# A change to a kernel

A Trainium2 kernel in raw Bass. Each change is traced through the code before it is run; then its result is given, and at the end why.

## The inputs

From the reference program:

~~~python
kernel_name = 'mk_conv_preact_d2_conv_nchw256_c097e9'
~~~

The reference program's inputs, by name, type and shape:

~~~text
x: float32 [4, 256, 64, 64]
L0_conv_cfc: float32 [256, 2]
L0_conv_theta_w: float32 [128, 256]
L0_conv_theta_b: float32 [128]
L0_conv_phi_w: float32 [128, 256]
L0_conv_phi_b: float32 [128]
L0_conv_g_w: float32 [128, 256]
L0_conv_g_b: float32 [128]
L0_conv_out_w: float32 [256, 128]
L0_conv_out_b: float32 [256]
L1_conv_w_qkv: float32 [768, 256]
L1_conv_w_out: float32 [256, 256]
L1_conv_b_out: float32 [256]
L1_conv_g: float32 [256]
~~~

## The kernel

This version passes the check below. Parts that the changes do not touch are left out, as marked.

~~~python
from contextlib import ExitStack
import concourse.bass as bass
from concourse import mybir
ALU = mybir.AluOpType
ACT = mybir.ActivationFunctionType
F32 = mybir.dt.float32
F32R = mybir.dt.float32r
AX = mybir.AxisListType
P = 128
N, C, L = 4, 256, 4096
KT = C // P
CH = C // 2
CK = 512
NCK = L // CK
QT = CK // P
NQ = 4
QW = L // NQ
JQ = QW // P
JT = L // P
GROUPS = 32
GC = C // GROUPS
STATS_AT=((1,1),(1,3))
PIECES = 4
EPS_GN = 1e-5
EPS_STD = 1e-5
EPS_LN = 1e-5
HEADS, DH = 8, 32
C_CFC0, C_CFC1, C_THB, C_PHB, C_GB, C_OUTB, C_BOUT, C_LNG = 0, 2, 4, 5, 6, 7, 9, 11
N_PAR = 13
def nonlocal_block(nc, x, par, wth, wph, wg, wout, x1):
    ctx = ExitStack()
    with ctx:
        def sb(name, shape, dt=F32):
            return ctx.enter_context(nc.sbuf_tensor(name, shape, dt))
        def sem(name):
            return ctx.enter_context(nc.semaphore(name))
# ... lines 37 to 55 left out
        pr = sb("pr", [P, N_PAR])
        ident = sb("ident", [P, P])
        ones = sb("ones", [P, P])
        grp = sb("grp", [P, P])
# ... lines 60 to 62 left out
        me = sb("me", [P, 2, KT])
# ... lines 64 to 70 left out
        psA = ctx.enter_context(nc.psum_tensor("psA", [P, 2, 2 * CK], F32))
        psT = ctx.enter_context(nc.psum_tensor("psT", [P, 3, CK], F32))
        psO = ctx.enter_context(nc.psum_tensor("psO", [P, CK], F32))
        w_loaded = sem("w_loaded")
# ... lines 75 to 79 left out
        consts = sem("consts")
        const_step = sem("const_step")
        gp_done = sem("gp_done")
        stats = sem("stats")
        step = sem("step")
# ... lines 85 to 112 left out
        A_BLOCK = QT * NQ + 2
        A_IMG = NCK + NCK * A_BLOCK + 2
        def a_idx(n, b, t, c):
            return n * A_IMG + NCK + b * A_BLOCK + t * NQ + c
        def a_tail(n, b):
            return n * A_IMG + NCK + (b + 1) * A_BLOCK + (QT * NQ if not isinstance(b, int) or b < NCK - 1 else 0)
        def read(uses):
            return uses + 2
        T_STAGE = JT + 1
        T_IMG = NCK * T_STAGE
        T_INV = JT
        assert T_STAGE % 3 == 0
        def t_base(n, b):
            return n * T_IMG + b * T_STAGE
        def used(uses):
            return uses + 3
        def turned(c):
            return psO[:, :] if c % 2 == 0 else psT[:, 1, :]
        def out_tile(k, has_th):
            return psA[:, 1, k * CK:(k + 1) * CK] if has_th else psA[:, k, 0:CK]
        def cell(par, t, q):
            return probs[:, (t * NQ + q) if par == 0 else (q * NQ + t), :]
# ... lines 135 to 137 left out
        @block.sync
        def _(sp):
            for i in range(PIECES):
                cols = slice(i * (L // PIECES), (i + 1) * (L // PIECES))
                sp.dma_start(xs[:, :, cols], x_v[0, :, :, cols]).then_inc(x_piece[i], 16)
            for dst, src in ((wth_s[:], wth.rearrange("(k p) o -> p k o", p=P)),
                             (wph_s[:], wph.rearrange("(k p) o -> p k o", p=P)),
                             (wg_s[:], wg.rearrange("(k p) o -> p k o", p=P)),
                             (wout_s[:], wout[:, :]), (pr[:], par[:, :])):
                sp.dma_start(dst, src).then_inc(w_loaded, 16)
            def stage(n, b, has_th):
                sp.wait_ge(res_free, 16 * (n * NCK + b + 1))
                sp.dma_start(res[:], x_v[n, :, :, bass.ds(b * CK, CK)]).then_inc(res_loaded, 16)
                if has_th:
                    sp.wait_ge(th_mm, n * NCK + b + 2)
                    sp.dma_start(sq[:], x_v[n, :, :, bass.ds((b + 2) * CK, CK)]).then_inc(sq_loaded, 16)
                sp.wait_ge(a_used, read(a_tail(n, b) + 2))
                sp.dma_start(x1_v[n, :, :, bass.ds(b * CK, CK)], res[:]).then_inc(res_free, 16)
            def load_x(n):
                for k in range(KT):
                    sp.dma_start(xs[:, k, :], x_v[n, :, k, :]).then_inc(x_loaded, 16)
            def image(n, last):
                sp.dma_start(sq[:], x_v[n, :, :, 0:CK]).then_inc(sq_loaded, 16)
                sp.wait_ge(th_mm, n * NCK + 1)
                sp.dma_start(sq[:], x_v[n, :, :, CK:2 * CK]).then_inc(sq_loaded, 16)
                sp.wait_ge(phi_mm, (n + 1) * NCK)
                if last:
                    sp.sem_inc(x_loaded, 16 * KT)
                else:
                    load_x(n + 1)
                with sp.Fori(0, (NCK - 2) // 2) as pair:
                    for e in range(2):
                        stage(n, pair * 2 + e, True)
                stage(n, NCK - 2, False)
                stage(n, NCK - 1, False)
            with sp.Fori(0, N - 1) as n:
                image(n, False)
            image(N - 1, True)
            sp.wait_ge(res_free, 16 * (N * NCK + 1))
        @block.gpsimd
        def _(pool):
            pool.memset(ident[:], 0.0).then_inc(const_step, 1)
            pool.memset(ones[:], 1.0).then_inc(consts, 1)
            pool.memset(tick[:, 0:1], 0.0).then_inc(res_free, 16)
            pool.memset(tick[:, 1:2], 0.0).then_inc(t_used, 3)
            pool.memset(tick[:, 2:3], 0.0).then_inc(a_used, 2)
            pool.memset(grp[:], 1.0 / GC).then_inc(const_step, 1)
            pool.wait_ge(const_step, 2)
            pool.affine_select(out=ident[:], in_=ident[:], compare_op=ALU.not_equal, fill=1.0, base=0,
                               pattern=[[-1, P]], channel_multiplier=1).then_inc(consts, 1)
            gv = grp[:].rearrange("p (a c) -> p a c", c=GC)
            pool.affine_select(out=gv, in_=gv, compare_op=ALU.is_ge, fill=0.0, base=0,
                               pattern=[[-GC, P // GC], [0, GC]], channel_multiplier=1).then_inc(const_step, 1)
            pool.wait_ge(const_step, 3)
            pool.affine_select(out=gv, in_=gv, compare_op=ALU.is_ge, fill=0.0, base=GC - 1,
                               pattern=[[GC, P // GC], [0, GC]], channel_multiplier=-1).then_inc(consts, 1)
            def carry(i):
                pool.tensor_tensor(tick[:, i:i + 1], ab[:, 0, 0:1], ab[:, 0, 0:1], ALU.add)
            def s_block(n, b):
                pool.wait_ge(sq_loaded, 16 * (n * NCK + b + 1))
                carry(0)
                for k in range(KT):
                    ins = pool.tensor_scalar(sq[:, k, :], sq[:, k, :], ab[:, 0, k:k + 1], ab[:, 1, k:k + 1],
                                             ALU.mult, ALU.add)
                ins.then_inc(sq_ready, 1)
            def stage(n, b, has_th):
                pool.wait_ge(res_loaded, 16 * (n * NCK + b + 1))
                carry(2)
                for k in range(KT):
                    ins = pool.tensor_scalar(res[:, k, :], res[:, k, :], ab[:, 2, k:k + 1], ab[:, 1, k:k + 1],
                                             ALU.mult, ALU.add)
                ins.then_inc(res_ready, 1)
                if has_th:
                    s_block(n, b + 2)
            with pool.Fori(0, N) as n:
                pool.wait_ge(ab_ready, n + 1)
                s_block(n, 0)
                s_block(n, 1)
                with pool.Fori(0, (NCK - 2) // 2) as pair:
                    for e in range(2):
                        stage(n, pair * 2 + e, True)
                stage(n, NCK - 2, False)
                stage(n, NCK - 1, False)
        @block.tensor
        def _(pe):
            pe.wait_ge(consts, 3)
            pe.wait_ge(w_loaded, 80)
            def three_pass(out, lh, ll, rh, rl, start, stop):
                pe.matmul(out, lh, rh, start=start, stop=False)
                pe.matmul(out, ll, rh, start=False, stop=False)
                return pe.matmul(out, lh, rl, start=False, stop=stop)
            def theta(n, b, out):
                pe.wait_ge(sq_ready, n * NCK + b + 1)
                for k in range(KT):
                    ins = pe.matmul(out, wth_s[:, k, :], sq[:, k, :], start=(k == 0), stop=(k == KT - 1))
                ins.then_inc(th_mm, 1)
            def scores(n, b, t, c):
                pe.wait_ge(a_used, read(a_idx(n, b, t, c) - 1))
                for h in range(2):
                    cols = slice(c * QW + h * CK, c * QW + (h + 1) * CK)
                    q = slice(t * P, (t + 1) * P)
                    ins = three_pass(psA[:, c % 2, h * CK:(h + 1) * CK], th_h[:, q], th_l[:, q],
                                     phi_h[:, cols], phi_l[:, cols], True, True)
                ins.then_inc(scored, 1)
            def turn(n, b, e, par, j):
                base = t_base(n, b)
                if j % JQ == 0:
                    pe.wait_ge(exped, (n * NCK + b + 1) * QT * NQ - NQ + j // JQ + 1)
                pe.wait_ge(t_used, used(base + j - 2))
                for t in range(QT):
                    ins = pe.transpose(psT[:, j % 3, t * P:(t + 1) * P],
                                       cell(par, t, j // JQ)[:, (j % JQ) * P:(j % JQ + 1) * P], ident[:])
                ins.then_inc(t_ready, 1)
            def weigh(n, b, j):
                pe.wait_ge(t_used, used(t_base(n, b) + j + 1))
                s = j % 4
                ins = three_pass(psO[:, :], gT_h[:, j, :], gT_l[:, j, :], pT_h[:, s, :], pT_l[:, s, :],
                                 j == 0, j == JT - 1)
                if j == JT - 1:
                    ins.then_inc(pv_done, 1)
            def group_means(n):
                pe.wait_ge(step, n * STEPS + 3)
                pe.matmul(psA[:, 0, 0:2 * KT], grp[:], me[:].rearrange("p a k -> p (a k)"),
                          start=True, stop=True).then_inc(gp_done, 1)
            def stage(n, b, e, par, has_a, has_th):
                base = t_base(n, b)
# ... lines 264 to 340 left out
        def _(act):
            def exp(n, b, par, t, c):
                if c == 0:
                    act.wait_ge(negmax, (n * NCK + b) * QT + t + 1)
                act.activation(cell(par, t, c), cell(par, t, c), ACT.Exp, bias=nm[:, t:t + 1],
                               accum_out=den[:, par, t, c:c + 1]).then_inc(exped, 1)
            def gate_root(n, i):
                src, dst, func, scale, at = ((3, 4, ACT.Sqrt, 1.0, R1), (7, 8, ACT.Sqrt, 1.0, R2),
                                             (9, 10, ACT.Exp, -1.0, R3))[i]
                act.wait_ge(step, n * STEPS + at)
                act.activation(sm[:, dst, :], sm[:, src, :], func, scale=scale).then_inc(root, 1)
            def s_chunk(c):
                cols = slice(c * CK, (c + 1) * CK)
                act.activation(xs[:, 0, cols], xs[:, 0, cols], ACT.Identity,
                               bias=ab[:, 1, 0:1], scale=ab[:, 0, 0:1]).then_inc(s0_ready, 1)
            def theta_h(n, b, src):
                act.wait_ge(th_mm, n * NCK + b + 1)
                act.activation(th_h[:], src, ACT.Identity,
                               bias=pr[:, C_THB:C_THB + 1]).then_inc(thh_ready, 1)
            def prob_h(n, b, e, j):
                act.wait_ge(t_ready, t_base(n, b) + j + 1)
                act.activation(pT_h[:, j % 4, :], psT[:, j % 3, :], ACT.Copy).then_inc(pTh_ready, 1)
            def stage(n, b, e, par, has_a, has_th):
# ... lines 364 to 385 left out
                if has_th:
                    theta_h(n, b + 2, psA[:, 0, 0:CK])
            act.wait_ge(w_loaded, 80)
            for i in range(3):
                gate_root(0, i)
# ... lines 391 to 393 left out
            with act.Fori(0, N) as n:
                for c in range(NCK + 1):
# ... lines 396 to 399 left out
                    if c < NCK:
                        act.wait_ge(g_mm, n * NCK + c + 1)
                        act.activation(probs[:, c % 2, 0:CK], psA[:, c % 2, CK:2 * CK], ACT.Identity,
                                       bias=pr[:, C_GB:C_GB + 1]).then_inc(g_copied, 1)
                        act.wait_ge(phi_mm, n * NCK + c + 1)
                        act.activation(phi_h[:, c * CK:(c + 1) * CK], psA[:, c % 2, 0:CK], ACT.Identity,
                                       bias=pr[:, C_PHB:C_PHB + 1]).then_inc(phih_ready, 1)
                    if c >= 1:
                        act.wait_ge(g_turned, n * NCK + c)
# ... lines 409 to 421 left out
        def _(dve):
            tt, ts_ = dve.tensor_tensor, dve.tensor_scalar
            mean, var = mv[:, :, 0], mv[:, :, 1]
            def channel_stats(c, k):
                return dve.bn_stats(bst[:, k, bass.ds(c, 1), :].rearrange("p a s -> p (a s)"),
                                    xs[:, k, bass.ds(c * CK, CK)])
            def chunk_stats(c):
                channel_stats(c, 0)
                channel_stats(c, 1).then_inc(stats, 1)
            def gate(n, part):
                first = (0, 3, R1, R2, R3)[part]
                count = [first]
                def link(ins):
                    count[0] += 1
                    ins.then_inc(step, 1)
                    dve.wait_ge(step, n * STEPS + count[0])
                if part == 0:
                    dve.wait_ge(stats, (n + 1) * NCK)
# ... lines 440 to 446 left out
                elif part == 1:
                    dve.wait_ge(gp_done, n + 1)
                    link(dve.tensor_copy(gs[:].rearrange("p a k -> p (a k)"), psA[:, 0, 0:2 * KT]))
                    link(tt(sm[:, 1, :], gs[:, 0, :], gs[:, 0, :], ALU.mult))
# ... lines 451 to 477 left out
            def s_chunk(c):
                cols = slice(c * CK, (c + 1) * CK)
                ts_(xs[:, 1, cols], xs[:, 1, cols], ab[:, 0, 1:2], ab[:, 1, 1:2],
                    ALU.mult, ALU.add).then_inc(s1_ready, 1)
            def evac(n, b, par, t, c):
                dve.wait_ge(scored, (n * NCK + b) * QT * NQ + t * NQ + c + 1)
                dve.tensor_scalar(cell(par, t, c), psA[:, c % 2, :], 1.0, None, ALU.mult, ALU.max,
                                  accum_out=mx[:, t, c:c + 1]).then_inc(a_used, 1)
            def neg_max(n, b, t):
                dve.wait_ge(a_used, read(a_idx(n, b, t, NQ)))
                dve.tensor_reduce(nm[:, t:t + 1], mx[:, t, :], AX.X, ALU.max, negate=True).then_inc(negmax, 1)
            def low(out, ps, bias, high):
                if bias is None:
                    return dve.tensor_tensor(out, ps, high.bitcast(F32), ALU.subtract)
                return dve.scalar_tensor_tensor(out=out, in0=ps, scalar=bias, in1=high.bitcast(F32),
                                                op0=ALU.add, op1=ALU.subtract)
            def theta_l(n, b, src, done, count):
                dve.wait_ge(thh_ready, n * NCK + b + 1)
                low(th_l[:], src, pr[:, C_THB:C_THB + 1], th_h[:]).then_inc(done, count)
            def prob_l(n, b, e, j):
                dve.wait_ge(pTh_ready, (n * NCK + b) * JT + j + 1)
                low(pT_l[:, j % 4, :], psT[:, j % 3, :], None, pT_h[:, j % 4, :]).then_inc(t_used, 1)
            def inverse_sums(n, b, par):
                dve.wait_ge(exped, (n * NCK + b + 1) * QT * NQ)
                dve.tensor_reduce(dsum[:, 0, :], den[:, par, :, :], AX.X, ALU.add).then_inc(sums, 1)
                dve.wait_ge(sums, (n * NCK + b) * 2 + 1)
                dve.reciprocal(dsum[:, 1, :], dsum[:, 0, :]).then_inc(sums, 1)
                dve.wait_ge(sums, (n * NCK + b) * 2 + 2)
                for t in range(QT):
                    ins = dve.tensor_scalar(dg[:, t, :], ident[:], dsum[:, 1, t:t + 1], None, ALU.mult)
                ins.then_inc(dg_ready, 1)
            def stage(n, b, e, par, has_a, has_th):
# ... lines 510 to 553 left out
                for k in range(KT):
# ... lines 555 to 559 left out
                    ins = dve.scalar_tensor_tensor(out=res[:, k, :], in0=out_tile(k, has_th),
                                                   scalar=pr[:, C_OUTB + k:C_OUTB + k + 1], in1=res[:, k, :],
                                                   op0=ALU.add, op1=ALU.add)
                    if k == 1 or not has_th:
                        ins.then_inc(a_used, 1)
            dve.wait_ge(consts, 3)
            for c in range(NCK):
                if c % (NCK // PIECES) == 0:
                    dve.wait_ge(x_piece[c // (NCK // PIECES)], 16)
                chunk_stats(c)
            dve.wait_ge(w_loaded, 80)
            for part in range(5):
                gate(0, part)
# ... lines 573 to 575 left out
            with dve.Fori(0, N) as n:
                for c in range(NCK + 1):
# ... lines 578 to 581 left out
                    if c < NCK:
                        dve.wait_ge(phih_ready, n * NCK + c + 1)
                        low(phi_l[:, c * CK:(c + 1) * CK], psA[:, c % 2, 0:CK], pr[:, C_PHB:C_PHB + 1],
                            phi_h[:, c * CK:(c + 1) * CK]).then_inc(a_used, 1)
                    if c >= 1:
                        dve.wait_ge(gTh_ready, n * NCK + c)
                        js = slice((c - 1) * QT, c * QT)
                        low(gT_l[:, js, :], turned(c - 1).rearrange("p (t q) -> p t q", t=QT), None,
                            gT_h[:, js, :]).then_inc(gTl_ready, 1)
                for t in range(QT):
# ... lines 592 to 602 left out
def linear_attention_block(nc, x1, par, wqkv, wout, y):
    ctx = ExitStack()
    with ctx:
        def sb(name, shape, dt=F32):
            return ctx.enter_context(nc.sbuf_tensor("l1_" + name, shape, dt))
        def sem(name):
            return ctx.enter_context(nc.semaphore("l1_" + name))
# ... lines 610 to 615 left out
        t_l = sb("t_l", [P, 2, KT, CK], F32R)
        wh = sb("wh", [P, KT, 3 * C], F32R)
        wl = sb("wl", [P, KT, 3 * C], F32R)
        wo = sb("wo", [P, KT, C])
        qs = sb("qs", [P, 2, 2, C])
        rq = sb("rq", [P, 2, 3, 2 * HEADS])
        kst = sb("kst", [P, KT, 2, NCK])
        kcol = sb("kcol", [P, 3, KT])
        cm = sb("cm", [P, KT, P])
        msum = sb("msum", [P, 2, KT])
        bc = sb("bc", [P, KT])
        pr = sb("pr", [P, N_PAR])
        ident = sb("ident", [P, P])
        omean = sb("omean", [P, P])
        grp = sb("grp", [P, P])
        tick = sb("tick", [P, 4])
        bst = sb("bst", [P, KT, NCK, 6])
        mv = sb("mv", [P, KT, 2])
        me = sb("me", [P, 2, KT])
        gs = sb("gs", [P, 2, KT])
        sm = sb("sm", [P, 6, KT])
        ab = sb("ab", [P, 2, KT])
        epsc = sb("epsc", [P, 1])
        wf = kraw[:, :, 0:3 * C]
        ke, kT = tf, qs[:].rearrange("p h t c -> p h (t c)")
        mTc = kraw[:, 0, 0:2 * C].rearrange("p (g o) -> p g o", g=KT)
# ... lines 642 to 649 left out
        ps = ctx.enter_context(nc.psum_tensor("l1_ps", [P, 8, CK], F32))
        w_loaded = sem("w_loaded")
        x_piece = [sem(f"x_piece{i}") for i in range(PIECES)]
        x_loaded = [sem("x_loaded0"), sem("x_loaded1")]
        y_stored = sem("y_stored")
        const_step = sem("const_step")
        consts = sem("consts")
        wh_ready = sem("wh_ready")
        wl_ready = sem("wl_ready")
        b_mean = sem("b_mean")
        bc_ready = sem("bc_ready")
        stats = sem("stats")
        step = sem("step")
        root = sem("root")
        gp_done = sem("gp_done")
        t_normed = sem("t_normed")
        th_ready = sem("th_ready")
# ... lines 667 to 680 left out
        k_exped = sem("k_exped")
        k_turned = sem("k_turned")
        kT_ready = sem("kT_ready")
        ctx_mm = sem("ctx_mm")
        m_step = sem("m_step")
        m_mm = sem("m_mm")
        y_mm = sem("y_mm")
        sq_ready = sem("sq_ready")
        ss_ready = sem("ss_ready")
        var_mm = sem("var_mm")
        log_ready = sem("log_ready")
        rstd_ready = sem("rstd_ready")
        yb_ready = sem("yb_ready")
        z_ready = sem("z_ready")
        y_ready = sem("y_ready")
        NP = NCK * 2
        NS = NCK * KT
        x1_v = x1.rearrange("n (k p) l -> n p k l", p=P)
        y_v = y.rearrange("n (k p) l -> n p k l", p=P)
        def chunk(c):
            return bass.ds(c * CK, CK)
        block = ctx.enter_context(nc.Block())
        @block.sync
        def _(sp):
            for i in range(PIECES):
                cols = slice(i * (L // PIECES), (i + 1) * (L // PIECES))
                sp.dma_start(xb[:, 0, :, cols], x1_v[0, :, :, cols]).then_inc(x_piece[i], 16)
                if i == 0:
                    for dst, src in ((wf, wqkv.rearrange("(k p) o -> p k o", p=P)),
                                     (wo[:], wout.rearrange("(k p) o -> p k o", p=P)), (pr[:], par[:, :])):
                        sp.dma_start(dst, src).then_inc(w_loaded, 16)
            for k in range(KT):
                sp.dma_start(xb[:, 1, k, :], x1_v[1, :, k, :]).then_inc(x_loaded[1], 16)
            for n in range(2, N):
                sp.wait_ge(y_stored, 16 * (NCK * (n - 1) + 1))
                for k in range(KT):
                    sp.dma_start(xb[:, n % 2, k, :], x1_v[n, :, k, :]).then_inc(x_loaded[n % 2], 16)
            sp.sem_inc(x_loaded[N % 2], 16 * KT)
            sp.wait_ge(y_stored, 16 * (NCK * N + 1))
        @block.gpsimd
        def _(pool):
            pool.memset(ident[:], 0.0).then_inc(const_step, 1)
            pool.memset(grp[:], 1.0 / GC).then_inc(const_step, 1)
            pool.memset(omean[:], 1.0 / C).then_inc(consts, 1)
            pool.memset(epsc[:], EPS_LN).then_inc(consts, 1)
            pool.memset(cm[:], 0.0).then_inc(consts, 1)
            for i, (s, count) in enumerate(((y_stored, 16), (yb_ready, 2), (log_ready, 2))):
                pool.memset(tick[:, i + 1:i + 2], 0.0).then_inc(s, count)
            pool.wait_ge(const_step, 2)
            pool.affine_select(out=ident[:], in_=ident[:], compare_op=ALU.not_equal, fill=1.0, base=0,
                               pattern=[[-1, P]], channel_multiplier=1).then_inc(consts, 1)
            gv = grp[:].rearrange("p (a c) -> p a c", c=GC)
            pool.affine_select(out=gv, in_=gv, compare_op=ALU.is_ge, fill=0.0, base=0,
                               pattern=[[-GC, P // GC], [0, GC]], channel_multiplier=1).then_inc(const_step, 1)
            pool.wait_ge(const_step, 3)
            pool.affine_select(out=gv, in_=gv, compare_op=ALU.is_ge, fill=0.0, base=GC - 1,
                               pattern=[[GC, P // GC], [0, GC]], channel_multiplier=-1).then_inc(consts, 1)
            def t_low(n, c, buf):
                pool.wait_ge(th_ready, n * NCK + c + 1)
                pool.tensor_tensor(t_l[:, buf, :, :], tf[:], t_h[:, buf, :, :].bitcast(F32),
                                   ALU.subtract).then_inc(tl_ready, 1)
            def q_norm(n, c, h):
                pool.wait_ge(q_inv, n * NP + c * 2 + h + 1)
                v = qs[:, h, :, :].rearrange("p t (a d) -> p (t a) d", d=DH)
                pool.tensor_tensor(v, v, rq[:, h, 2, :].unsqueeze(2).to_broadcast([P, 2 * HEADS, DH]),
                                   ALU.mult).then_inc(q_normed, 1)
            def chunk_qkv(n, c, buf, more):
                q_norm(n, c, 0)
                if more:
                    t_low(n, c + 1, 1 - buf)
                q_norm(n, c, 1)
            t_low(0, 0, 0)
            with pool.Fori(0, N) as n:
                with pool.Fori(0, NCK // 2 - 1) as pair:
                    for e in range(2):
                        chunk_qkv(n, pair * 2 + e, e, True)
                chunk_qkv(n, NCK - 2, 0, True)
                chunk_qkv(n, NCK - 1, 1, False)
                t_low(n + 1, 0, 0)
                with pool.Fori(0, NCK // 2) as pair:
                    for e in range(2):
                        pool.wait_ge(sq_ready, n * NCK + pair * 2 + e + 1)
                        pool.tensor_tensor(ssq[:, e, :], sqr[:, e, 0, :], sqr[:, e, 1, :],
                                           ALU.add).then_inc(ss_ready, 1)
        @block.tensor
        def _(pe):
            pe.wait_ge(consts, 5)
            pe.wait_ge(w_loaded, 48)
            for k in range(KT):
                ins = pe.matmul(ps[:, 0, 0:1], omean[:], pr[:, C_BOUT + k:C_BOUT + k + 1],
                                start=(k == 0), stop=(k == KT - 1))
            ins.then_inc(b_mean, 1)
            pe.wait_ge(wh_ready, KT)
            pe.wait_ge(wl_ready, KT)
            def qv(n, c, buf, h, first):
                if first:
                    pe.wait_ge(yb_ready, n * NCK + 1 + h)
                else:
                    pe.wait_ge(v_copied, n * NP + c * 2 + h - 1)
                for t in range(2):
                    at = slice((2 * h + t) * P, (2 * h + t + 1) * P)
                    for k in range(KT):
                        for i, (a, b) in enumerate(((t_h, wh), (t_l, wh), (t_h, wl))):
                            ins = pe.matmul(ps[:, 2 * h + t, :], a[:, buf, k, at], b[:, k, 0:2 * C],
                                            start=(k == 0 and i == 0), stop=(k == KT - 1 and i == 2))
                ins.then_inc(qv_mm, 1)
            def k_proj(n, c, buf, o, first):
                if first:
                    pe.wait_ge(log_ready, n * NCK + 1 + o)
                else:
                    pe.wait_ge(k_copied, n * NS + c * KT + o - 1)
                w = slice((4 + o) * P, (5 + o) * P)
                for k in range(KT):
                    for i, (a, b) in enumerate(((wh, t_h), (wl, t_h), (wh, t_l))):
                        ins = pe.matmul(ps[:, 4 + o, :], a[:, k, w], b[:, buf, k, :],
                                        start=(k == 0 and i == 0), stop=(k == KT - 1 and i == 2))
                ins.then_inc(k_mm, 1)
            def q_turn(n, c, h, first):
                pe.wait_ge(q_normed, n * NP + c * 2 + h + 1)
                if not first:
                    pe.wait_ge(q_copied, n * NP + c * 2 + h - 1)
                for o in range(KT):
                    for t in range(2):
                        ins = pe.transpose(ps[:, 6 + h, (2 * o + t) * P:(2 * o + t + 1) * P],
                                           qs[:, h, t, o * P:(o + 1) * P], ident[:])
                ins.then_inc(q_turned, 1)
            def chunk_qkv(n, c, buf, first, second=False):
                pe.wait_ge(tl_ready, n * NCK + c + 1)
                pe.wait_ge(th_ready, n * NCK + c + 1)
                qv(n, c, buf, 0, first)
                k_proj(n, c, buf, 0, first)
                if not first:
                    q_turn(n, c - 1, 1, second)
                qv(n, c, buf, 1, first)
                k_proj(n, c, buf, 1, first)
                q_turn(n, c, 0, first)
            def k_turn(n, c, o, first):
                pe.wait_ge(k_exped, n * NS + c * KT + o + 1)
                if not first:
                    pe.wait_ge(kT_ready, n * NS + c * KT + o - 1)
                for t in range(QT):
                    ins = pe.transpose(ps[:, 4 + o, t * P:(t + 1) * P], ke[:, o, t * P:(t + 1) * P], ident[:])
                ins.then_inc(k_turned, 1)
            def context(n, c, o, start, stop):
                pe.wait_ge(kT_ready, n * NS + c * KT + o + 1)
                for t in range(QT):
                    ins = pe.matmul(ps[:, 6 + o, 0:P], kT[:, o, t * P:(t + 1) * P],
                                    vT[:, c * QT + t, o * P:(o + 1) * P],
                                    start=(start and t == 0), stop=(stop and t == QT - 1),
                                    skip_group_check=True)
                ins.then_inc(ctx_mm, 1)
            def y_prod(n, c, par, first):
                if not first:
                    pe.wait_ge(yb_ready, n * NCK + c + 1)
                for o in range(KT):
                    for g in range(KT):
                        ins = pe.matmul(ps[:, 2 * par + o, :], mTc[:, g, o * P:(o + 1) * P], q[:, g, chunk(c)],
                                        start=(g == 0), stop=(g == KT - 1))
                ins.then_inc(y_mm, 1)
            def var(n, c, par):
                pe.wait_ge(ss_ready, n * NCK + c + 1)
                pe.matmul(ps[:, 4 + par, :], omean[:], ssq[:, par, :], start=True, stop=True).then_inc(var_mm, 1)
            def group_means(n):
                pe.wait_ge(step, n * G_STEPS + 3)
                pe.matmul(ps[:, 6, 0:2 * KT], grp[:], me[:].rearrange("p a k -> p (a k)"),
                          start=True, stop=True).then_inc(gp_done, 1)
            group_means(0)
            with pe.Fori(0, N) as n:
                chunk_qkv(n, 0, 0, True)
                chunk_qkv(n, 1, 1, False, True)
                with pe.Fori(1, NCK // 2) as pair:
                    for e in range(2):
                        chunk_qkv(n, pair * 2 + e, e, False)
                q_turn(n, NCK - 1, 1, False)
                for o in range(KT):
                    k_turn(n, 0, o, True)
                for o in range(KT):
                    k_turn(n, 1, o, False)
                    if o == 0:
                        pe.wait_ge(q_copied, (n + 1) * NP)
                    context(n, 0, o, True, False)
                with pe.Fori(2, NCK) as c:
                    for o in range(KT):
                        k_turn(n, c, o, False)
                        context(n, c - 1, o, False, False)
                for o in range(KT):
                    context(n, NCK - 1, o, False, True)
                pe.wait_ge(m_step, n * M_STEPS + 3)
                for g in range(KT):
                    ins = pe.transpose(ps[:, 0, g * P:(g + 1) * P], cm[:, g, :], ident[:])
                ins.then_inc(m_mm, 1)
                pe.wait_ge(m_step, n * M_STEPS + 4)
                for g in range(KT):
                    ins = pe.matmul(ps[:, 1, g * C:(g + 1) * C], cT[:, g, :], wo[:, g, :], start=True, stop=True)
                ins.then_inc(m_mm, 1)
                group_means(n + 1)
                pe.wait_ge(m_step, (n + 1) * M_STEPS)
                y_prod(n, 0, 0, True)
# ... lines 879 to 886 left out
        def _(act):
            act.wait_ge(w_loaded, 48)
            for k in range(KT):
                act.activation(wh[:, k, 0:C], wf[:, k, 0:C], ACT.Copy)
                act.activation(wh[:, k, C:2 * C], wf[:, k, 2 * C:3 * C], ACT.Copy)
                act.activation(wh[:, k, 2 * C:3 * C], wf[:, k, C:2 * C], ACT.Copy).then_inc(wh_ready, 1)
            act.wait_ge(consts, 5)
            def t_high(n, c, buf):
                act.wait_ge(t_normed, n * NCK + c + 1)
                act.activation(t_h[:, buf, :, :], tf[:], ACT.Copy).then_inc(th_ready, 1)
            def q_exp(n, c, h):
                act.wait_ge(q_shifted, n * NP + c * 2 + h + 1)
                act.activation(qs[:, h, :, :], qs[:, h, :, :], ACT.Exp).then_inc(q_exped, 1)
            def v_copy(n, c, h):
                act.activation(vT[:, bass.ds(c * QT + 2 * h, 2), :], ps[:, 2 * h:2 * h + 2, C:2 * C],
                               ACT.Copy).then_inc(v_copied, 1)
            def q_copy(n, c, h):
                act.wait_ge(q_turned, n * NP + c * 2 + h + 1)
                act.activation(q[:, :, bass.ds(c * CK + h * 2 * P, 2 * P)],
                               ps[:, 6 + h, :].rearrange("p (o t) -> p o t", o=KT), ACT.Copy).then_inc(q_copied, 1)
            def chunk_qkv(n, c, buf, first, more):
                q_exp(n, c, 0)
                v_copy(n, c, 0)
                if more:
                    t_high(n, c + 1, 1 - buf)
                if not first:
                    q_copy(n, c - 1, 1)
                q_exp(n, c, 1)
                v_copy(n, c, 1)
                q_copy(n, c, 0)
            def k_exp(n, c, o, first):
                if not first:
                    act.wait_ge(k_turned, n * NS + c * KT + o - 1)
                act.activation(ke[:, o, :], kraw[:, o, chunk(c)], ACT.Exp, bias=kcol[:, 0, o:o + 1],
                               accum_out=kst[:, o, 1, bass.ds(c, 1)]).then_inc(k_exped, 1)
            def square(n, c, par):
                act.wait_ge(y_mm, n * NCK + c + 1)
                for o in range(KT):
                    ins = act.activation(sqr[:, par, o, :], ps[:, 2 * par + o, :], ACT.Square, bias=bc[:, o:o + 1])
                ins.then_inc(sq_ready, 1)
            def y_copy(n, c, par, first):
                if not first:
                    act.wait_ge(y_ready, n * NCK + c - 1)
                for o in range(KT):
                    ins = act.activation(yb[:, par, o, :], ps[:, 2 * par + o, :], ACT.Identity, bias=bc[:, o:o + 1])
                ins.then_inc(yb_ready, 1)
            def inverse_deviation(n, c, par):
                act.wait_ge(var_mm, n * NCK + c + 1)
                act.activation(logv[:, par, :], ps[:, 4 + par, :], ACT.Ln, bias=epsc[:, 0:1]).then_inc(log_ready, 1)
                act.wait_ge(log_ready, n * NCK + c + 3)
                act.activation(rstd[:, par, :], logv[:, par, :], ACT.Exp, scale=-0.5).then_inc(rstd_ready, 1)
            def store(n, c):
                act.wait_ge(y_ready, n * NCK + c + 1)
                act.dma_start(y_v[n, :, :, chunk(c)], xb[:, n % 2, :, chunk(c)]).then_inc(y_stored, 16)
            act.wait_ge(bc_ready, 2)
            def next_image(n):
                act.wait_ge(step, n * G_STEPS + G_ROOT)
                act.activation(sm[:, 4, :], sm[:, 3, :], ACT.Sqrt).then_inc(root, 1)
                act.preload_act_table_set("natural_log_exp_and_others")
                t_high(n, 0, 0)
            next_image(0)
            with act.Fori(0, N) as n:
                chunk_qkv(n, 0, 0, True, True)
                chunk_qkv(n, 1, 1, False, True)
                with act.Fori(1, NCK // 2 - 1) as pair:
                    for e in range(2):
                        chunk_qkv(n, pair * 2 + e, e, False, True)
                chunk_qkv(n, NCK - 2, 0, False, True)
                chunk_qkv(n, NCK - 1, 1, False, False)
                q_copy(n, NCK - 1, 1)
                act.wait_ge(k_negmax, n + 1)
                for o in range(KT):
                    k_exp(n, 0, o, True)
                with act.Fori(1, NCK) as c:
                    for o in range(KT):
                        k_exp(n, c, o, False)
                next_image(n + 1)
                act.wait_ge(y_stored, 16 * (n * NCK + 1))
                for e in range(2):
                    square(n, e, e)
                    y_copy(n, e, e, True)
                inverse_deviation(n, 0, 0)
                with act.Fori(1, NCK // 2) as pair:
                    for e in range(2):
                        square(n, pair * 2 + e, e)
                        y_copy(n, pair * 2 + e, e, False)
                        inverse_deviation(n, pair * 2 + e - 1, 1 - e)
                        store(n, pair * 2 + e - 2)
                inverse_deviation(n, NCK - 1, 1)
                store(n, NCK - 2)
                store(n, NCK - 1)
        @block.vector
        def _(dve):
            dve.wait_ge(w_loaded, 48)
            dve.wait_ge(consts, 5)
            dve.wait_ge(b_mean, 1)
            dve.tensor_copy(msum[:, 0, 0:1], ps[:, 0, 0:1]).then_inc(bc_ready, 1)
            dve.wait_ge(bc_ready, 1)
            dve.tensor_scalar(bc[:], pr[:, C_BOUT:C_BOUT + KT], msum[:, 0, 0:1], None,
                              ALU.subtract).then_inc(bc_ready, 1)
            for k in range(KT):
                dve.wait_ge(wh_ready, k + 1)
                for dst, src in ((0, 0), (C, 2 * C), (2 * C, C)):
                    ins = dve.tensor_tensor(wl[:, k, dst:dst + C], wf[:, k, src:src + C],
                                            wh[:, k, dst:dst + C].bitcast(F32), ALU.subtract)
                ins.then_inc(wl_ready, 1)
            def heads(ap):
                return ap.rearrange("p t (a d) -> p t a d", d=DH)
            def t_norm(n, c, half, first=False):
                if not first:
                    dve.wait_ge(tl_ready, n * NCK + c)
                for k in range(KT):
                    ins = dve.tensor_scalar(tf[:, k, :], xb[:, half, k, chunk(c)], ab[:, 0, k:k + 1],
                                            ab[:, 1, k:k + 1], ALU.mult, ALU.add)
                ins.then_inc(t_normed, 1)
            def q_shift(n, c, h):
                i = n * NP + c * 2 + h
                dve.wait_ge(qv_mm, i + 1)
                src = heads(ps[:, 2 * h:2 * h + 2, 0:C])
                dve.tensor_reduce(rq[:, h, 0, :], src, AX.X, ALU.max).then_inc(q_maxed, 1)
                dve.wait_ge(q_maxed, i + 1)
                dve.tensor_tensor(heads(qs[:, h, :, :]), src,
                                  rq[:, h, 0, :].rearrange("p (t a) -> p t a", t=2).unsqueeze(3)
                                  .to_broadcast([P, 2, HEADS, DH]), ALU.subtract).then_inc(q_shifted, 1)
            def q_sum(n, c, h):
                i = n * NP + c * 2 + h
                dve.wait_ge(q_exped, i + 1)
                dve.tensor_reduce(rq[:, h, 1, :], heads(qs[:, h, :, :]), AX.X, ALU.add).then_inc(q_summed, 1)
                dve.wait_ge(q_summed, i + 1)
                dve.reciprocal(rq[:, h, 2, :], rq[:, h, 1, :]).then_inc(q_inv, 1)
            def k_copy(n, c, o):
                dve.wait_ge(k_mm, n * NS + c * KT + o + 1)
                dve.tensor_scalar(kraw[:, o, chunk(c)], ps[:, 4 + o, :], 1.0, None, ALU.mult, ALU.max,
                                  accum_out=kst[:, o, 0, bass.ds(c, 1)]).then_inc(k_copied, 1)
            def kT_copy(n, c, o, first):
                if not first:
                    dve.wait_ge(ctx_mm, n * NS + c * KT + o - 1)
                dve.wait_ge(k_turned, n * NS + c * KT + o + 1)
                dve.tensor_copy(kT[:, o, :], ps[:, 4 + o, :]).then_inc(kT_ready, 1)
            def z_and_y(n, c, par, half):
                dve.wait_ge(rstd_ready, n * NCK + c + 1)
                for o in range(KT):
                    ins = tt(yb[:, par, o, :], yb[:, par, o, :], rstd[:, par, :], ALU.mult)
                ins.then_inc(z_ready, 1)
                dve.wait_ge(z_ready, n * NCK + c + 1)
                for o in range(KT):
                    at = xb[:, half, o, chunk(c)]
                    ins = dve.scalar_tensor_tensor(out=at, in0=yb[:, par, o, :], scalar=pr[:, C_LNG + o:C_LNG + o + 1],
                                                   in1=at, op0=ALU.mult, op1=ALU.add)
                ins.then_inc(y_ready, 1)
# ... lines 1037 to 1039 left out
                def __init__(self, sem, first, done=0):
                    self.sem, self.first, self.done = sem, first, done
                def __call__(self, ins):
                    self.done += 1
                    ins.then_inc(self.sem, 1)
                    dve.wait_ge(self.sem, self.first + self.done)
            def channel_means(n):
                link = Steps(step, n * G_STEPS)
                dve.wait_ge(stats, (n + 1) * NCK)
                dve.memset(tick[:, 0:1], 0.0)
                for k in range(KT):
                    ins = dve.bn_aggr(mv[:, k, :], bst[:, k, :, :])
                link(ins)
                dve.tensor_copy(me[:, 0, :], mean)
                link(tt(sm[:, 0, :], mean, mean, ALU.mult))
                link(tt(me[:, 1, :], sm[:, 0, :], var, ALU.add))
            def norm_columns(n):
                link = Steps(step, n * G_STEPS, 3)
                dve.wait_ge(gp_done, n + 1)
                link(dve.tensor_copy(gs[:].rearrange("p a k -> p (a k)"), ps[:, 6, 0:2 * KT]))
                link(tt(sm[:, 1, :], gs[:, 0, :], gs[:, 0, :], ALU.mult))
                link(tt(sm[:, 2, :], gs[:, 1, :], sm[:, 1, :], ALU.subtract))
                link(dve.tensor_scalar(sm[:, 3, :], sm[:, 2, :], EPS_GN, None, ALU.add))
                assert link.done == G_ROOT
                dve.wait_ge(root, n + 1)
                link(dve.reciprocal(ab[:, 0, :], sm[:, 4, :]))
                link(dve.scalar_tensor_tensor(out=ab[:, 1, :], in0=gs[:, 0, :], scalar=-1.0, in1=ab[:, 0, :],
                                              op0=ALU.mult, op1=ALU.mult))
                assert link.done == G_STEPS
            def chunk_stats(c, buf):
                for k in range(KT):
                    ins = dve.bn_stats(bst[:, k, bass.ds(c, 1), :].rearrange("p a s -> p (a s)"),
                                       xb[:, buf, k, chunk(c)])
                ins.then_inc(stats, 1)
            for c in range(NCK):
                if c % (NCK // PIECES) == 0:
                    dve.wait_ge(x_piece[c // (NCK // PIECES)], 16)
                chunk_stats(c, 0)
            channel_means(0)
            norm_columns(0)
            t_norm(0, 0, 0, True)
            with dve.Fori(0, N // 2) as two:
              for half in range(2):
                n = two * 2 + half
                def chunk_qk(c):
                    q_shift(n, c, 0)
                    k_copy(n, c, 0)
                    q_sum(n, c, 0)
                    q_shift(n, c, 1)
                    k_copy(n, c, 1)
                    q_sum(n, c, 1)
                with dve.Fori(0, NCK - 1) as c:
                    t_norm(n, c + 1, half)
                    chunk_qk(c)
                chunk_qk(NCK - 1)
                dve.wait_ge(k_copied, (n + 1) * NS)
                dve.tensor_reduce(kcol[:, 0, :], kst[:, :, 0, :], AX.X, ALU.max, negate=True).then_inc(k_negmax, 1)
                dve.wait_ge(x_loaded[1 - half], two * 16 * KT + 16 * KT)
                for o in range(KT):
                    kT_copy(n, 0, o, True)
                chunk_stats(0, 1 - half)
                with dve.Fori(1, NCK) as c:
                    for o in range(KT):
                        kT_copy(n, c, o, False)
                    chunk_stats(c, 1 - half)
                channel_means(n + 1)
                mlink = Steps(m_step, n * M_STEPS)
                dve.wait_ge(k_exped, (n + 1) * NS)
                mlink(dve.tensor_reduce(kcol[:, 1, :], kst[:, :, 1, :], AX.X, ALU.add))
                mlink(dve.reciprocal(kcol[:, 2, :], kcol[:, 1, :]))
                dve.wait_ge(ctx_mm, (n + 1) * NS)
                for g in range(KT):
                    for a in range(P // DH):
                        r = slice(a * DH, (a + 1) * DH)
                        ins = dve.tensor_scalar(cm[r, g, r], ps[r, 6 + g, r], DH ** -0.5 / L, None, ALU.mult)
                mlink(ins)
                dve.wait_ge(m_mm, 2 * n + 1)
                mlink(dve.tensor_copy(kraw[:, 0, 4 * C:5 * C], ps[:, 0, 0:KT * P]))
                dve.wait_ge(m_mm, 2 * n + 2)
                for g in range(KT):
                    ins = dve.tensor_scalar(mT[:, g, :], ps[:, 1, g * C:(g + 1) * C], kcol[:, 2, g:g + 1], None,
                                            ALU.mult)
                mlink(ins)
                mlink(dve.tensor_reduce(msum[:, 0, :], mT, AX.X, ALU.add))
                mlink(dve.tensor_scalar(msum[:, 1, :], msum[:, 0, :], -1.0 / C, None, ALU.mult))
                for g in range(KT):
                    ins = dve.tensor_scalar(mTc[:, g, :], mT[:, g, :], msum[:, 1, g:g + 1], None, ALU.add)
                ins.then_inc(m_step, 1)
                norm_columns(n + 1)
# ... lines 1129 to 1132 left out
G_ROOT, G_STEPS, M_STEPS = 7, 9, 8
def program(nc, x, par, wth, wph, wg, wout, wqkv, wo, y):
    x1 = nc.dram_tensor("x1_between", [N, C, L], F32, kind="Internal").ap()
    nonlocal_block(nc, x, par, wth, wph, wg, wout, x1)
    linear_attention_block(nc, x1, par, wqkv, wo, y)
def kernel(**inputs):
    import numpy as np
    import concourse.bacc as bacc
    from concourse.bass_utils import run_bass_kernel_spmd
    def columns(a):
        return np.asarray(a).reshape(-1, P).T
    i = {name: np.asarray(a) for name, a in inputs.items()}
    par = np.concatenate([columns(a) for a in (
        i["L0_conv_cfc"][:, 0], i["L0_conv_cfc"][:, 1], i["L0_conv_theta_b"], i["L0_conv_phi_b"], i["L0_conv_g_b"],
        i["L0_conv_out_b"], i["L1_conv_b_out"], i["L1_conv_g"])], axis=1)
    arrays = {"x": i["x"].reshape(N, C, L), "par": par, "wth": i["L0_conv_theta_w"].T, "wph": i["L0_conv_phi_w"].T,
              "wg": i["L0_conv_g_w"].T, "wout": i["L0_conv_out_w"].T, "wqkv": i["L1_conv_w_qkv"].T,
              "wo": i["L1_conv_w_out"].T}
    nc = bacc.Bacc("TRN2", target_bir_lowering=False, num_devices=1)
    fed, args = {}, []
    for name, a in arrays.items():
        fed[f"in_{name}"] = np.ascontiguousarray(a)
        args.append(nc.dram_tensor(f"in_{name}", a.shape, mybir.dt.from_np(a.dtype), kind="ExternalInput").ap())
    args.append(nc.dram_tensor("out_y", [N, C, L], F32, kind="ExternalOutput").ap())
# ... lines 1157 to 1160 left out
~~~

## The check

Each version is built for the chip and then run in the instruction-level simulator with its race detector on. The run must end, and the outputs must be finite and agree with the reference within bounds. A version can fail by a data race, a semaphore race, a deadlock, NaN or inf, wrong values, a read of memory that it has not written, or a refusal by the build. The simulator fills memory that was never written with NaN and refuses most reads of bytes that still belong to an earlier tile.

## Change 1, to the kernel above

~~~diff
--- before.py
+++ after.py
@@ -705,10 +705,9 @@
             for i in range(PIECES):
                 cols = slice(i * (L // PIECES), (i + 1) * (L // PIECES))
                 sp.dma_start(xb[:, 0, :, cols], x1_v[0, :, :, cols]).then_inc(x_piece[i], 16)
-                if i == 0:
-                    for dst, src in ((wf, wqkv.rearrange("(k p) o -> p k o", p=P)),
-                                     (wo[:], wout.rearrange("(k p) o -> p k o", p=P)), (pr[:], par[:, :])):
-                        sp.dma_start(dst, src).then_inc(w_loaded, 16)
+            for dst, src in ((wf, wqkv.rearrange("(k p) o -> p k o", p=P)),
+                             (wo[:], wout.rearrange("(k p) o -> p k o", p=P)), (pr[:], par[:, :])):
+                sp.dma_start(dst, src).then_inc(w_loaded, 16)
             for k in range(KT):
                 sp.dma_start(xb[:, 1, k, :], x1_v[1, :, k, :]).then_inc(x_loaded[1], 16)
             for n in range(2, N):
@@ -764,7 +763,12 @@
                                            ALU.add).then_inc(ss_ready, 1)
         @block.tensor
         def _(pe):
+            def group_means(n):
+                pe.wait_ge(step, n * G_STEPS + 3)
+                pe.matmul(ps[:, 6, 0:2 * KT], grp[:], me[:].rearrange("p a k -> p (a k)"),
+                          start=True, stop=True).then_inc(gp_done, 1)
             pe.wait_ge(consts, 5)
+            group_means(0)
             pe.wait_ge(w_loaded, 48)
             for k in range(KT):
                 ins = pe.matmul(ps[:, 0, 0:1], omean[:], pr[:, C_BOUT + k:C_BOUT + k + 1],
@@ -840,11 +844,6 @@
             def var(n, c, par):
                 pe.wait_ge(ss_ready, n * NCK + c + 1)
                 pe.matmul(ps[:, 4 + par, :], omean[:], ssq[:, par, :], start=True, stop=True).then_inc(var_mm, 1)
-            def group_means(n):
-                pe.wait_ge(step, n * G_STEPS + 3)
-                pe.matmul(ps[:, 6, 0:2 * KT], grp[:], me[:].rearrange("p a k -> p (a k)"),
-                          start=True, stop=True).then_inc(gp_done, 1)
-            group_means(0)
             with pe.Fori(0, N) as n:
                 chunk_qkv(n, 0, 0, True)
                 chunk_qkv(n, 1, 1, False, True)
@@ -977,19 +976,6 @@
                 store(n, NCK - 1)
         @block.vector
         def _(dve):
-            dve.wait_ge(w_loaded, 48)
-            dve.wait_ge(consts, 5)
-            dve.wait_ge(b_mean, 1)
-            dve.tensor_copy(msum[:, 0, 0:1], ps[:, 0, 0:1]).then_inc(bc_ready, 1)
-            dve.wait_ge(bc_ready, 1)
-            dve.tensor_scalar(bc[:], pr[:, C_BOUT:C_BOUT + KT], msum[:, 0, 0:1], None,
-                              ALU.subtract).then_inc(bc_ready, 1)
-            for k in range(KT):
-                dve.wait_ge(wh_ready, k + 1)
-                for dst, src in ((0, 0), (C, 2 * C), (2 * C, C)):
-                    ins = dve.tensor_tensor(wl[:, k, dst:dst + C], wf[:, k, src:src + C],
-                                            wh[:, k, dst:dst + C].bitcast(F32), ALU.subtract)
-                ins.then_inc(wl_ready, 1)
             def heads(ap):
                 return ap.rearrange("p t (a d) -> p t a d", d=DH)
             def t_norm(n, c, half, first=False):
@@ -1078,6 +1064,19 @@
             channel_means(0)
             norm_columns(0)
             t_norm(0, 0, 0, True)
+            dve.wait_ge(w_loaded, 48)
+            dve.wait_ge(consts, 5)
+            dve.wait_ge(b_mean, 1)
+            dve.tensor_copy(msum[:, 0, 0:1], ps[:, 0, 0:1]).then_inc(bc_ready, 1)
+            dve.wait_ge(bc_ready, 1)
+            dve.tensor_scalar(bc[:], pr[:, C_BOUT:C_BOUT + KT], msum[:, 0, 0:1], None,
+                              ALU.subtract).then_inc(bc_ready, 1)
+            for k in range(KT):
+                dve.wait_ge(wh_ready, k + 1)
+                for dst, src in ((0, 0), (C, 2 * C), (2 * C, C)):
+                    ins = dve.tensor_tensor(wl[:, k, dst:dst + C], wf[:, k, src:src + C],
+                                            wh[:, k, dst:dst + C].bitcast(F32), ALU.subtract)
+                ins.then_inc(wl_ready, 1)
             with dve.Fori(0, N // 2) as two:
               for half in range(2):
                 n = two * 2 + half
~~~

### Trace

1. The hunks, in order, all in `linear_attention_block`.
   - Sync: the three weight DMAs (`wf`, `wo`, `pr`, on `w_loaded`) move from after piece 0 to after all four `x_piece` DMAs.
   - Tensor, first: `group_means` is defined at the top, and `group_means(0)` runs after `consts` 5 and before `w_loaded` 48. It touches `ps` bank 6, `grp`, `me`, `step` and `gp_done`.
   - Tensor, second: the old definition and call are removed.
   - Vector, first: the opening block (`w_loaded`, `consts`, `b_mean`, `bc_ready`, `wh_ready`, `wl_ready`; `msum`, `bc`, `wl`) is removed.
   - Vector, second: the same block returns after `t_norm(0, 0, 0, True)`.
   - The scalar and gpsimd blocks are unchanged.

2. Sync hunk. `w_loaded` still collects 3 x 16 = 48, and its waiters all wait for 48, so no partial count is used. Each `x_piece[i]` still gets 16. Could `wf`, a view of `kraw`, be overwritten before it is consumed? `k_copy` writes `kraw` only inside the image loop and behind its wait on `k_mm`, which the tensor engine raises only after its `wl_ready` wait, so the vector's own reads of `wf` are covered. The scalar reads are covered by the `wh_ready` waits. The move changes only time.

3. Tensor hunk. `group_means(0)` waits `step >= 3`, and then multiplies `grp` by `me`. `grp` is final once `consts` reaches 5: omean, epsc, cm, the ident select and the last grp select give five increments. `me` is written by the vector engine in `channel_means(0)`, whose third `link` is `step` = 3; the `tensor_copy` into `me[:, 0, :]` has no increment of its own but precedes the second link on the same in-order queue. The operands are fp32 SBUF and the output is PSUM, as before, so they are legal.

4. PSUM of that matmul: bank 6. `b_mean` uses bank 0. The vector engine reads bank 6 after `gp_done >= 1`, while the tensor engine's next write is to bank 0. `q_turn` later writes bank 6 only after `q_normed`, which depends on the vector's image loop, after `norm_columns`. Different banks do not collide, and the bank 6 accesses are ordered.

5. Does the tensor queue stall at `step >= 3`? The vector must reach three steps without the tensor engine. Its new start is `chunk_stats` on `x_piece[0..3]`, then `channel_means(0)`: `stats >= NCK` = 8, met by 8 calls, and then three links. No tensor result is needed, so `step` = 3 arrives, the matmul runs and `gp_done` = 1.

6. Now `norm_columns(0)` on the vector. `link = Steps(step, 0, 3)`; after `gp_done` the four links bring `step` to 4, 5, 6, 7, and `assert link.done == G_ROOT` holds at 7. Next comes `dve.wait_ge(root, n + 1)`, that is `root >= 1`. Who increments `root`? In this block it is `act.activation(sm[:, 4, :], sm[:, 3, :], ACT.Sqrt).then_inc(root, 1)` in `next_image`. The first block's `root` is another semaphore, since the names here carry the prefix `l1_`.

7. The scalar queue up to `next_image(0)`: `w_loaded` 48, the six `wh` copies (`wh_ready` to 2), `consts` 5, and then `act.wait_ge(bc_ready, 2)`, followed by `next_image(0)`. So the Sqrt is behind `bc_ready >= 2`.

8. Who raises `bc_ready`? Only the two vector instructions of the moved block: the `tensor_copy` into `msum` and the `tensor_scalar` into `bc`. In the new order both stand after `norm_columns(0)` and `t_norm(0, 0, 0, True)`. Could any other line preload it? The gpsimd `tick` memsets raise `y_stored`, `yb_ready` and `log_ready`, not `bc_ready` or `root`. The scalar body is fully printed, and its queue cannot pass the wait.

9. Hence a cycle: vector waits for `root` 1 (has 0); scalar waits for `bc_ready` 2 (has 0); the vector issues the increments only after its wait. Before the change the `bc_ready` pair came first on the vector, needing only `b_mean`, so no cycle existed.

10. State at the stop: the tensor engine has passed `group_means(0)`, performed `b_mean`, and stands at `wl_ready >= 2`, at 0. Gpsimd stands at `th_ready >= 1` in `t_low(0, 0, 0)`. Sync waits on `y_stored`. Nothing is left that can move.

11. The rest: `t_norm` before the block writes `tf` from `ab` and `xb`, none of which the moved block touches, so no race arises there. The omitted lines, among them 1129 to 1132, come after the blocked wait or outside this chain. The cycle holds on every schedule, with no earlier fault found in the moved accesses. Forecast: the run stops with the vector engine at `root` and the scalar engine at `bc_ready`, a deadlock.

Verdict before the run: it deadlocks (chance of passing: 2 in 100).

### Result

The version deadlocked.

~~~text
DeadlockException: Deadlock detected!
simulate(): machine quiescent with 10 timeline(s) still parked — deadlock:
  Core 0: ACT waits for DVE, DVE waits for ACT.
  The program has branches, so an instruction said to be still to come may never run.
  Core 0: ACT is stuck at I-5617 (EventSemaphore, just before kernel.py:943): l1_bc_ready (Sem155) is 0 and must be >= 2. DVE I-6090 (TensorCopy, kernel.py:1070) would add 1, but comes 5 instructions after I-6081, where DVE is stuck; 1 more instruction would add to it.
  Core 0: DVE is stuck at I-6081 (Reciprocal, kernel.py:1051): l1_root (Sem158) is 0 and must be >= 1. ACT I-5618 (Activation, kernel.py:943) would add 1, but comes 2 instructions after I-5617, where ACT is stuck; 1 more instruction would add to it.
  Core 0: PL is stuck at I-4948 (TensorTensor, kernel.py:739): l1_th_ready (Sem161) is 0 and must be >= 1. ACT I-5621 (Activation, kernel.py:895) would add 1, but comes 4 instructions after I-5617, where ACT is stuck; 6 more instructions would add to it.
  Core 0: PE is stuck at I-5071 (RegisterMove, just after kernel.py:774): l1_wl_ready (Sem153) is 0 and must be >= 2. DVE I-6096 (TensorTensor, kernel.py:1077) would add 1, but 
~~~

## Trying a fix

Step 9 names this cycle: DVE I-6081 needs `l1_root` 1, ACT I-5617 needs `l1_bc_ready` 2, both 0; PL and PE park behind them. Only `square` and `y_copy` use `bc`, so the scalar wait can follow `next_image(0)`, leaving the vector's new order intact.

~~~diff
--- before.py
+++ after.py
@@ -938,5 +938,4 @@
                 act.wait_ge(y_ready, n * NCK + c + 1)
                 act.dma_start(y_v[n, :, :, chunk(c)], xb[:, n % 2, :, chunk(c)]).then_inc(y_stored, 16)
-            act.wait_ge(bc_ready, 2)
             def next_image(n):
                 act.wait_ge(step, n * G_STEPS + G_ROOT)
@@ -945,4 +944,5 @@
                 t_high(n, 0, 0)
             next_image(0)
+            act.wait_ge(bc_ready, 2)
             with act.Fori(0, N) as n:
                 chunk_qkv(n, 0, 0, True, True)
~~~

The Sqrt now needs only `w_loaded`, `consts` and `step` 7, so `root` reaches 1, the vector finishes `t_norm(0, 0, 0, True)`, and `t_high` can run. The later `bc_ready` wait needs `b_mean`, which needs nothing from scalar. `bc` stays ordered before `square`. The new risk is that `t_h` and `t_l` are written before `wl` is computed; an overlap with `wf` or `wh` would sit in left-out declarations, but their simultaneous use in the loop makes it unlikely. Chance of passing: 93 in 100.

The patched version passed the check.

The pass confirms that the wait placed after `next_image(0)` breaks the cycle in the simulator; the patched version was not run on a chip. It cures the fault, keeps every hunk of the change and still holds the wait before the image loop. The printed lines declare `t_l`, `wh` and `wl` as SBUF tensors of their own; only the declarations of `t_h` and of `kraw`, behind `wf`, are left out, so that `t_h` overlaps neither `wf` nor `wh` was a guess. The loop does not read `wf`, whose bytes serve there as `kraw`. Moving the `bc_ready` pair between `channel_means(0)` and `norm_columns(0)` should also serve, untested.

## Why change 1 failed

Two in-order queues deadlock when each waits ahead of the increment that the other needs. The rule comes from the code's wait order and the message. Before the change the `bc_ready` pair stood ahead of the vector's `root` wait. The Trainium skill's page on debugging hangs names an unsatisfiable set of semaphore waits as a cause of kernel hangs, so a chip would likely hang too; not run.

The trace in hindsight. Steps 6 to 9 decided it and hold. Recounted: three `consts` memsets plus two selects give 5, three links plus four give `step` 7, and `w_loaded` is 48. The message confirms step 10 for the tensor engine and for gpsimd. Step 11 set aside the left-out lines, and the cycle does not rest on them. The patched version passed with the early `group_means(0)` and the later weight loads in it, so together they did no harm in the simulator; no run tested either alone.

To carry over. When a block of increments is moved later on one queue past a wait, follow that wait to the queue that raises it, and check that no wait ahead of the raising instruction needs the moved increments.
